# A change to a kernel

A Trainium2 kernel in raw Bass. Each change is traced through the code before it is run; then its result is given, and at the end why.

## The inputs

From the reference program:

~~~python
kernel_name = 'mk_macaron_d1_jaxref_r2_a0cfcf'
_drawn_inputs = setup_inputs
def setup_inputs(seed: int=0):
    np.random.seed(seed)
    _w = jnp.asarray
    def _L0_attn_setup():
        import jax, jax.numpy as jnp
        import numpy as np
        import math
        B, T, E = (1, 1024, 512)
        H = 16
        D = E // H
        L = 64
        key = jax.random.key(seed)
        ks = jax.random.split(key, 7)
        s = lambda fan: 1.0 / math.sqrt(fan)
        return {'hidden_states': jax.random.normal(ks[0], (B, T, E), dtype=jnp.float32), 'Wq': jax.random.normal(ks[1], (E, E), dtype=jnp.float32) * s(E), 'Wk_down': jax.random.normal(ks[2], (L, E), dtype=jnp.float32) * s(E), 'Wv_down': jax.random.normal(ks[3], (L, E), dtype=jnp.float32) * s(E), 'q_to_latent': jax.random.normal(ks[4], (H, D, L), dtype=jnp.float32) * s(D), 'v_up': jax.random.normal(ks[5], (H, L, D), dtype=jnp.float32) * s(L), 'Wout': jax.random.normal(ks[6], (E, E), dtype=jnp.float32) * s(E)}
    _L0_attn_in = _L0_attn_setup()
    def _L0_ffn_setup():
        import jax, jax.numpy as jnp
        import numpy as np
        CAPACITY_RATIO = 0.75
        key = jax.random.key(seed)
        k1, k2, k3 = jax.random.split(key, 3)
        B, L, D = (4, 4096, 512)
        x = jax.random.normal(k1, (B, L, D), dtype=jnp.float32)
        w_router = jax.random.normal(k2, (D,), dtype=jnp.float32) * 0.02
        w_block = jax.random.normal(k3, (D, D), dtype=jnp.float32) * 0.02
        return {'x': x, 'w_router': w_router, 'w_block': w_block}
    _L0_ffn_in = _L0_ffn_setup()
    _d = {'L0_attn_hidden_states': _L0_attn_in['hidden_states'], 'L0_attn_Wq': _L0_attn_in['Wq'], 'L0_attn_Wk_down': _L0_attn_in['Wk_down'], 'L0_attn_Wv_down': _L0_attn_in['Wv_down'], 'L0_attn_q_to_latent': _L0_attn_in['q_to_latent'], 'L0_attn_v_up': _L0_attn_in['v_up'], 'L0_attn_Wout': _L0_attn_in['Wout'], 'L0_ffn_w_router': _L0_ffn_in['w_router'], 'L0_ffn_w_block': _L0_ffn_in['w_block']}
    _x0 = _d['L0_attn_hidden_states']
    _d['L0_attn_hidden_states'] = jax.random.normal(jax.random.fold_in(jax.random.key(seed), 1), (8, 1024, 512), dtype=_x0.dtype)
    del _x0
    return _d
def setup_inputs(seed=0):
    import zlib
    import numpy as np
    out = dict(_drawn_inputs(seed))
    spreads = {}
    factors = {}
    for name, (base, spread) in spreads.items():
        noise = np.random.default_rng([zlib.crc32(name.encode()), seed]).standard_normal(out[name].shape)
        drawn = base * np.exp(spread * noise) if base else spread * noise
        out[name] = jnp.asarray(drawn.astype(out[name].dtype))
    for name, factor in factors.items():
        out[name] = (out[name] * factor).astype(out[name].dtype)
    return out
~~~

## The kernel

This version passes the check below. Parts that the changes do not touch are left out, as marked.

~~~python
from contextlib import ExitStack
import concourse.bass as bass
from concourse import mybir
F32 = mybir.dt.float32
F32R = mybir.dt.float32r
BF16 = mybir.dt.bfloat16
ACT = mybir.ActivationFunctionType
ALU = mybir.AluOpType
AX_X = mybir.AxisListType.X
P = 128
BANK = 512
EPS = 1e-5
CAPACITY = 0.75
FAR = -1e30
LEAD = 19
SLOTS = 6
def macaron(nc, x, w_q, w_lat, w_qk, w_vu, w_out, w_router, w_block, scratch_q, scratch_o, out):
    B, T, E = x.shape
    L, HD = w_qk.shape
    DH = 32
    NT = T // P
    NK = E // P
    NQ = HD // P
    HQ = P // DH
    NC = T // BANK
    TC = NT // NC
    KEEP = max(1, int(T * CAPACITY))
    SCALE = float(L) ** -0.5
    assert 2 * L == P and HD == E and (NT, NK, NQ, NC, TC) == (8, 4, 4, 2, 4)
    ROWS = 3 * DH
    STACK = 16 * 3
    USES = HQ * 2 * (1 + 2)
    RAW = 16 * (4 + 3 * NK)
    CONSTS = 7
    CHUNKS = tuple(reversed(range(NC)))
    maxima = []
    for g in range(NQ):
        maxima += [("MX", g, i, (h,)) for i in range(TC, NT) for h in range(HQ)] + [("XT", g, 1)]
        maxima += [("MX", g, i, (2 * p, 2 * p + 1)) for i in range(TC) for p in range(2)] + [("XT", g, 0)]
    uses = [(g, c, jp, h) for g in range(NQ) for c in CHUNKS for jp in range(2 * (c + 1)) for h in range(HQ)]
    steps = [(g, c, jp) for g in range(NQ) for c in CHUNKS for jp in range(2 * (c + 1))]
    fill = [("V", 0), ("V", 1), ("V", 2), ("V", 3), ("K", 1, 1), ("KD", 1, 1), ("Q", 2, 1), ("QST", 1, 1), ("QD", 1, 1),
            ("V", 4), ("V", 5), ("K", 1, 0), ("KD", 1, 0), ("Q", 2, 0), ("QST", 1, 0), ("QD", 1, 0),
            ("V", 6), ("V", 7), ("Q", 3, 1), ("Q", 3, 0)]
    sched = [("Q", 0, 1), ("Q", 0, 0), ("K", 0, 1), ("KD", 0, 1), ("QST", 0, 1), ("QD", 0, 1), ("Q", 1, 1),
             ("K", 0, 0), ("KD", 0, 0), ("QST", 0, 0), ("QD", 0, 0), ("Q", 1, 0)]
    at = 0
    for u in range(len(uses)):
        g, r = u // USES, u % USES
        if g + 2 < NQ:
            sched += {USES - 6: [("K", g + 2, 1), ("KD", g + 2, 1)], USES - 4: [("QST", g + 2, 1), ("QD", g + 2, 1)],
                      USES - 2: [("K", g + 2, 0)]}.get(r, [])
        if 1 <= g < NQ - 1:
            sched += {0: [("KD", g + 1, 0)], 3: [("QST", g + 1, 0), ("QD", g + 1, 0)]}.get(r, [])
        upto = min(len(maxima), -(-(u + LEAD) * len(maxima) // len(uses)))
        while at < upto:
            sched.append(maxima[at])
            if u == 0 and fill:
                sched.append(fill.pop(0))
            at += 1
        if u == 0:
            sched += fill
        sched.append(("S", u))
        if u % HQ == 1 and u > HQ:
            sched.append(("PV", u // HQ - 1))
        if u % HQ == 3 and u > HQ:
            sched.append(("DEN", u // HQ - 1))
    last = len(steps) - 1
    sched += [("PV", last), ("DEN", last)]
    uses_of_m = [e for e in sched if e[0] in ("K", "MX", "XT")]
    m_index = {e: n + 1 for n, e in enumerate(uses_of_m)}
    N_M = len(uses_of_m)
    q_order = [e[1:] for e in sched if e[0] == "Q"]
    def order_of(g, c):
        return NC * g + CHUNKS.index(c) + 1
    def width(c, j):
        return BANK - max(0, P * j - BANK * c)
    def diagonal(u):
        g, c, jp, h = uses[u]
        return 2 * jp >= TC * c
# ... lines 81 to 86 left out
    with ExitStack() as ctx:
        def sb(name, shape, dt=F32, stack=ctx):
            return stack.enter_context(nc.sbuf_tensor(name, shape, dt))
        def sem(name):
            return ctx.enter_context(nc.semaphore(name))
# ... lines 92 to 95 left out
        wkv_h, wkv_l = sb("wkv_h", [P, HD], F32R), sb("wkv_l", [P, HD], F32R)
        wr_h, wr_l = sb("wr_h", [P, NK], F32R), sb("wr_l", [P, NK], F32R)
        ident = sb("ident", [P, P])
        ident_b = sb("ident_b", [P, P], BF16)
        mask_b = sb("mask_b", [P, P], BF16)
# ... lines 101 to 110 left out
        n_eq = sb("n_eq", [P, NT])
        sel = sb("sel", [P, NT])
        rest = sb("rest", [P, NT])
        gain = sb("gain", [P, NT])
        shift = sb("shift", [P, NT])
        mx = sb("mx", [P, NC, HQ, TC])
        mxt = sb("mxt", [HQ * TC, P], F32R)
        acc_sb = sb("acc_sb", [P, BANK])
        ht = sb("ht", [P, NQ, T])
        lat_h, lat_l = sb("lat_h", [P, T], F32R), sb("lat_l", [P, T], F32R)
        with ExitStack() as turn:
            nt_h, nt_l = sb("nt_h", [P, NK, T], F32R, turn), sb("nt_l", [P, NK, T], F32R, turn)
        pr = sb("pr", [P, SLOTS, 2 * BANK])
        dsum = sb("dsum", [P, HQ, BANK])
        with ExitStack() as turn:
            act_out = sb("act_out", [P, NT, E], F32, turn)
        v_sb = sb("v_sb", [P, NT, HD])
        with ExitStack() as turn:
            norm = sb("norm", [P, 4, E], F32, turn)
        kst_h, kst_l = sb("kst_h", [P, BANK], F32R), sb("kst_l", [P, BANK], F32R)
        qst_h, qst_l = sb("qst_h", [P, BANK], F32R), sb("qst_l", [P, BANK], F32R)
        ks = sb("ks", [P, 2, NC, HQ, BANK], F32R)
# ... lines 133 to 136 left out
        qs = sb("qs", [P, 2, NC, HQ, BANK], F32R)
# ... lines 138 to 146 left out
        def ps(name, banks):
            return ctx.enter_context(nc.psum_tensor(name, [P, banks * BANK], F32))
        score = [ps("score0", 2), ps("score1", 2)]
        mxp = ps("mxp", 2)
        acc, den = ps("acc", 1), ps("den", 1)
        turned = [score[0][:, 0:BANK], score[0][:, BANK:2 * BANK]]
        prod = [score[1][:, 0:BANK], score[1][:, BANK:2 * BANK]]
        vbank = [acc, den]
        raw_in, split, scr_out = sem("raw_in"), sem("split"), sem("scr_out")
        pool_init, consts = sem("pool_init"), sem("consts")
        loop_sems = []
        def lsem(name):
            s = sem(name)
            loop_sems.append(s)
            return s
# ... lines 162 to 165 left out
        sc_done, srow_ready, scol_done, scol_ready = lsem("sc_done"), lsem("srow_ready"), lsem("scol_done"), lsem("scol_ready")
        z_done, gelu_ready, x1_ready = lsem("z_done"), lsem("gelu_ready"), lsem("x1_ready")
        lat_done, lath_ready, latl_ready = lsem("lat_done"), lsem("lath_ready"), lsem("latl_ready")
        q_done, q_ready, v_done, v_ready = lsem("q_done"), lsem("q_ready"), lsem("v_done"), lsem("v_ready")
        kh_ready, qh_ready, ql_ready = lsem("kh_ready"), lsem("qh_ready"), lsem("ql_ready")
        k_stack, q_stack, m_stack = lsem("k_stack"), lsem("q_stack"), lsem("m_stack")
        m_done, m_free = lsem("m_done"), lsem("m_free")
        s_done, exp_ready, mask_ready, sum_ready = lsem("s_done"), lsem("exp_ready"), lsem("mask_ready"), lsem("sum_ready")
        pv_done, den_done, bank_free, heads_ready = lsem("pv_done"), lsem("den_done"), lsem("bank_free"), lsem("heads_ready")
        oh_ready, ol_ready, o_done = lsem("oh_ready"), lsem("ol_ready"), lsem("o_done")
        dve_step, arrived = lsem("dve_step"), lsem("arrived")
        go, passed = sem("go"), sem("passed")
        first, final = loop_sems[0].num, loop_sems[-1].num
        assert [s.num for s in loop_sems] == list(range(first, final + 1)) and passed.num == go.num + 1
        block = ctx.enter_context(nc.Block())
        def end_of_sequence(eng):
            eng.sem_inc(arrived, 1)
            eng.wait_ge(go, 1)
            eng.sem_inc(passed, 1)
        @block.sync
        def _(sp):
# ... lines 187 to 201 left out
            with sp.Fori(0, B) as b:
# ... lines 203 to 206 left out
                def stack(dst, order, signal):
                    for r, src in enumerate(order):
                        sp.dma_start(dst[r * DH:(r + 1) * DH, :, :].bitcast(F32), src[:].bitcast(F32)).then_inc(signal, 16)
                sp.wait_ge(x1_ready, NT)
                for e in sched:
                    if e[0] in ("KD", "QD"):
                        g, c = e[1:]
                        if g >= 2:
                            sp.wait_ge(s_done, USES * (g - 2) + (USES if c == 0 else 4 * HQ))
                        if e[0] == "KD":
                            sp.wait_ge(m_free, m_index[("K", g, c)])
# ... lines 218 to 246 left out
        def _(pool):
            nc.gpsimd.memset(ident[:], 0.0).then_inc(pool_init, 1)
            nc.gpsimd.memset(ident_b[:], 0.0).then_inc(pool_init, 1)
            nc.gpsimd.memset(mask_b[:], 0.0).then_inc(pool_init, 1)
            nc.gpsimd.memset(earlier[:], 1.0).then_inc(pool_init, 1)
            nc.gpsimd.memset(ones[:], 1.0).then_inc(consts, 1)
            nc.gpsimd.memset(half[:], -0.5).then_inc(consts, 1)
            pool.wait_ge(pool_init, 4)
            for m in (ident, ident_b):
                nc.gpsimd.affine_select(out=m[:], in_=m[:], compare_op=ALU.not_equal, fill=1.0, base=0,
                                        pattern=[[-1, P]], channel_multiplier=1).then_inc(consts, 1)
            nc.gpsimd.affine_select(out=mask_b[:], in_=mask_b[:], compare_op=ALU.is_ge, fill=FAR, base=0,
                                    pattern=[[-1, P]], channel_multiplier=1).then_inc(consts, 1)
            nc.gpsimd.affine_select(out=earlier[:], in_=earlier[:], compare_op=ALU.is_gt, fill=0.0, base=T - P,
                                    pattern=[[-1, T]], channel_multiplier=1).then_inc(consts, 1)
            pool.wait_ge(consts, CONSTS)
            with pool.Fori(0, B):
                def rstd_of(s):
                    for c in range(NC):
                        k = slice(TC * c, TC * (c + 1))
                        pool.wait_ge(var_ready, NC * s + c + 1)
                        nc.gpsimd.tensor_tensor(rstd[:, k], var[:, k], half[:, k], ALU.pow).then_inc(rstd_ready, 1)
                rstd_of(0)
                rstd_of(1)
                for e in sched:
                    if e[0] == "QST":
                        g, c = e[1:]
                        pool.wait_ge(qh_ready, order_of(g, c))
                        nc.gpsimd.tensor_tensor(qst_l[:], ht[:, g, c * BANK:(c + 1) * BANK], qst_h[:].bitcast(F32),
                                                ALU.subtract).then_inc(ql_ready, 1)
                    elif e[0] == "S":
                        u = e[1]
                        g, c, jp, h = uses[u]
                        w0, w1 = width(c, 2 * jp), width(c, 2 * jp + 1)
                        slot = pr[:, u % SLOTS, :]
                        pool.wait_ge(exp_ready, u + 1)
                        if u >= HQ:
                            pool.wait_ge(den_done, u // HQ)
                        if diagonal(u):
                            tri = slot[:, 0:2 * w0].rearrange("p (a b) -> p a b", a=2)[:, :, 0:P]
                            nc.gpsimd.affine_select(out=tri, in_=tri, compare_op=ALU.is_ge, fill=0.0, base=0,
                                                    pattern=[[0, 2], [1, P]], channel_multiplier=-1
                                                    ).then_inc(mask_ready, 1)
                            pool.wait_ge(mask_ready, masks_upto[u + 1])
                            nc.gpsimd.tensor_copy(dsum[:, h, 0:P], slot[:, 0:P]).then_inc(sum_ready, 1)
                        nc.gpsimd.tensor_tensor(dsum[:, h, w0 - w1:w0], slot[:, w0 - w1:w0], slot[:, w0:w0 + w1], ALU.add
                                                ).then_inc(sum_ready, 1)
                rstd_of(2)
                end_of_sequence(pool)
        @block.scalar
        def _(act):
            act.wait_ge(raw_in, RAW)
            for n, (dst, raw) in enumerate(weight_parts_h):
                if n == 5:
                    act.wait_ge(scr_out, 32)
                nc.scalar.activation(dst, raw, ACT.Copy).then_inc(split, 1)
                act.wait_ge(split, 2 * n + 2)
            act.wait_ge(consts, CONSTS)
            with act.Fori(0, B):
                def normalise(s, tiles):
                    for i in tiles:
                        n = NT * s + i
                        src = xin if s == 0 else x1
                        act.wait_ge(nmr_ready, NC * s + i // TC + 1)
                        if n >= 4:
                            act.wait_ge(turn_done, n - 3)
                        if s == 2 and i == 0:
                            act.wait_ge(q_stack, STACK * NQ * NC)
                            act.wait_ge(k_stack, STACK * NQ * NC)
                        nc.scalar.activation(norm[:, i % 4, :], src[:, i, :], ACT.Identity, bias=nmr[:, i:i + 1],
                                             scale=rstd[:, i:i + 1]).then_inc(norm_ready, 1)
                def turned_high(s, tiles):
                    for i in tiles:
                        n = NT * s + i
                        act.wait_ge(turn_done, n + 1)
                        if s == 1:
                            act.wait_ge(z_done, i + 1)
                        if s == 2:
                            act.wait_ge(o_done, i + 1)
                        nc.scalar.activation(nt_h[:, :, P * i:P * (i + 1)],
                                             turned[i % 2].rearrange("p (k t) -> p k t", k=NK), ACT.Copy
                                             ).then_inc(nth_ready, 1)
                def score_row(f, c):
                    act.wait_ge(sc_done, NC * f + c + 1)
                    nc.scalar.activation(srow[:, c * BANK:(c + 1) * BANK], mxp[:, c * BANK:(c + 1) * BANK], ACT.Copy
                                         ).then_inc(srow_ready, 1)
                def gelu(f, tiles):
                    for i in tiles:
                        act.wait_ge(z_done, NT * f + i + 1)
                        nc.scalar.activation(act_out[:, i, :], prod[i % 2], ACT.Gelu_apprx_tanh).then_inc(gelu_ready, 1)
                def first_half(s):
                    for i in range(TC):
                        turned_high(s, [i])
                        normalise(s, [TC + i])
# ... lines 341 to 355 left out
                for e in sched:
                    if e[0] == "Q":
                        g, c = e[1:]
                        n = q_order.index((g, c))
                        act.wait_ge(q_done, n + 1)
                        nc.scalar.activation(ht[:, g, c * BANK:(c + 1) * BANK], prod[n % 2], ACT.Copy).then_inc(q_ready, 1)
                    elif e[0] == "K":
                        g, c = e[1:]
                        act.wait_ge(m_done, m_index[e])
                        if order_of(g, c) > 1:
                            act.wait_ge(k_stack, STACK * (order_of(g, c) - 1))
                        nc.scalar.activation(kst_h[:], mxp[:, 0:BANK], ACT.Copy).then_inc(kh_ready, 1)
                    elif e[0] == "QST":
                        g, c = e[1:]
                        act.wait_ge(q_ready, q_order.index((g, c)) + 1)
                        if order_of(g, c) > 1:
                            act.wait_ge(q_stack, STACK * (order_of(g, c) - 1))
                        nc.scalar.activation(qst_h[:], ht[:, g, c * BANK:(c + 1) * BANK], ACT.Copy).then_inc(qh_ready, 1)
                    elif e[0] == "S":
                        u = e[1]
                        g, c, jp, h = uses[u]
                        w0, w1 = width(c, 2 * jp), width(c, 2 * jp + 1)
                        if u == 0:
                            act.wait_ge(q_done, NQ * NC)
                        act.wait_ge(s_done, u + 1)
                        if u >= SLOTS:
                            act.wait_ge(pv_done, (u - SLOTS) // HQ + 1)
                            act.wait_ge(sum_ready, sums_upto[u - SLOTS + 1])
                        nc.scalar.activation(pr[:, u % SLOTS, 0:w0 + w1], score[u % 2][:, BANK - w0:BANK + w1], ACT.Exp,
                                             scale=SCALE).then_inc(exp_ready, 1)
                act.wait_ge(heads_ready, NQ * NC)
                for c in range(NC):
                    for g in range(NQ):
                        nc.scalar.activation(nt_h[:, g, c * BANK:(c + 1) * BANK], ht[:, g, c * BANK:(c + 1) * BANK],
                                             ACT.Copy).then_inc(oh_ready, 1)
                normalise(2, range(TC))
                first_half(2)
                act.wait_ge(s_done, USES * NQ)
                score_row(1, 0)
                turned_high(2, range(TC, NT))
                score_row(1, 1)
                act.wait_ge(pv_done, len(steps))
                gelu(1, range(NT))
                end_of_sequence(act)
        @block.tensor
        def _(pe):
            pe.wait_ge(consts, CONSTS)
            pe.wait_ge(split, 2 * len(weight_parts_h))
            def passes(o, a, b, n, a_cols, b_cols, rows=slice(0, P)):
                terms = [(a[0], b[0]), (a[0], b[1]), (a[1], b[0])]
                for k in range(n):
                    for t, (lhs, rhs) in enumerate(terms):
                        m = pe.matmul(o, a_cols(lhs, k), b_cols(rhs, k), start=(k == 0 and t == 0),
                                      stop=(k == n - 1 and t == 2))
                return m
            with pe.Fori(0, B):
                nt = (nt_h, nt_l)
                def turn_tiles(s, tiles):
                    for i in tiles:
                        n = NT * s + i
                        pe.wait_ge(norm_ready, n + 1)
                        if s == 2 and i < 2:
                            pe.wait_ge(exp_ready, USES * NQ)
                        elif n >= 2:
                            pe.wait_ge(ntl_ready, n - 1)
                        for k in range(NK):
                            m = pe.transpose(turned[i % 2][:, k * P:(k + 1) * P], norm[:, i % 4, k * P:(k + 1) * P], ident[:])
                        m.then_inc(turn_done, 1)
                def scores(f, c):
                    pe.wait_ge(ntl_ready, NT * 2 * f + TC * (c + 1))
                    if f == 1:
                        pe.wait_ge(m_free, N_M)
                    passes(mxp[:, c * BANK:(c + 1) * BANK], (wr_h, wr_l), nt, NK,
                           lambda w, k: w[:, k:k + 1].broadcast_to([P, P]),
                           lambda t, k: t[:, k, c * BANK:(c + 1) * BANK]).then_inc(sc_done, 1)
                def ffn(f):
# ... lines 432 to 438 left out
                    for i in range(NT):
# ... lines 440 to 443 left out
                        passes(prod[i % 2], nt, (wb_h, wb_l), NK, lambda t, k: t[:, k, P * i:P * (i + 1)],
                               lambda w, k: w[:, k, :]).then_inc(z_done, 1)
                turn_tiles(0, range(TC))
                scores(0, 0)
# ... lines 448 to 450 left out
                for c in range(NC):
                    turn_tiles(1, range(TC * c, TC * (c + 1)))
                    pe.wait_ge(ntl_ready, NT + TC * (c + 1))
                    passes(mxp[:, c * BANK:(c + 1) * BANK], (wlat_h, wlat_l), nt, NK, lambda w, k: w[:, k, :],
                           lambda t, k: t[:, k, c * BANK:(c + 1) * BANK]).then_inc(lat_done, 1)
                for e in sched:
                    if e[0] == "Q":
# ... lines 458 to 463 left out
                        passes(prod[n % 2], (w2_h, w2_l), nt, NK, lambda w, k: w[:, k, P * g:P * (g + 1)],
                               lambda t, k: t[:, k, c * BANK:(c + 1) * BANK]).then_inc(q_done, 1)
                    elif e[0] == "V":
                        i = e[1]
                        if i < 2:
                            pe.wait_ge(scol_ready, 1)
                        else:
                            pe.wait_ge(v_ready, i - 1)
                        pe.wait_ge(latl_ready, NC)
                        passes(vbank[i % 2][:], (lat_h, lat_l), (wkv_h, wkv_l), 1, lambda t, k: t[L:P, P * i:P * (i + 1)],
                               lambda w, k: w[L:P, :]).then_inc(v_done, 1)
                    elif e[0] == "K":
                        g, c = e[1:]
                        if m_index[e] == 1:
                            pe.wait_ge(latl_ready, NC)
                        else:
                            pe.wait_ge(m_free, m_index[e] - 1)
                        passes(mxp[:, 0:BANK], (wkv_h, wkv_l), (lat_h, lat_l), 1, lambda w, k: w[0:L, P * g:P * (g + 1)],
                               lambda t, k: t[0:L, c * BANK:(c + 1) * BANK]).then_inc(m_done, 1)
                    elif e[0] == "MX":
                        g, i, heads = e[1:]
                        pe.wait_ge(m_free, m_index[e] - 1)
                        tc = i // TC
                        if (i % TC, heads[0]) == (0, 0):
                            pe.wait_ge(k_stack, STACK * NC * (g + 1))
                            pe.wait_ge(q_stack, STACK * order_of(g, tc))
                        for n, h in enumerate(heads):
                            lhs = qs[0:ROWS, g % 2, tc, h, P * (i % TC):P * (i % TC + 1)]
                            keys = P * (i + 1)
                            for c in range(NC):
                                w = min(BANK, keys - BANK * c)
                                if w <= 0:
                                    continue
                                own = BANK * (n + c)
                                ends = keys == BANK * c + w
                                pe.matmul(mxp[:, own:own + w], lhs, ks[0:ROWS, g % 2, c, h, 0:w],
                                          start=True, stop=not ends, skip_group_check=True)
                                if ends:
                                    m = pe.matmul(mxp[:, own + w - P:own + w], ident_b[:], mask_b[:], start=False, stop=True,
                                                  skip_group_check=True)
                        m.then_inc(m_done, 1)
                    elif e[0] == "XT":
                        g, c = e[1:]
                        pe.wait_ge(m_free, m_index[e] - 1)
                        pe.transpose(mxp[0:HQ * TC, 0:P], mx[:, c, :, :].rearrange("p h i -> p (h i)"), ident[:]
                                     ).then_inc(m_done, 1)
                    elif e[0] == "S":
                        u = e[1]
                        g, c, jp, h = uses[u]
                        if u == 0:
                            pe.wait_ge(ntl_ready, 2 * NT)
                        elif u == 1:
                            pe.wait_ge(q_ready, NQ * NC)
                        else:
                            pe.wait_ge(exp_ready, u - 1)
                        if (jp, h) == (0, 0):
                            pe.wait_ge(m_stack, 16 * order_of(g, c))
                        for n in range(2):
                            j = 2 * jp + n
                            w = width(c, j)
                            own = BANK - w if n == 0 else BANK
                            m = pe.matmul(score[u % 2][:, own:own + w], ks[0:ROWS + 1, g % 2, j // TC, h, P * (j % TC):P * (j % TC + 1)],
                                          qs[0:ROWS + 1, g % 2, c, h, BANK - w:BANK], start=True, stop=True)
                        m.then_inc(s_done, 1)
                    elif e[0] == "PV":
                        q = e[1]
                        g, c, jp = steps[q]
                        pe.wait_ge(exp_ready, HQ * (q + 1))
                        pe.wait_ge(mask_ready, masks_upto[HQ * (q + 1)])
                        if q == 0:
                            pe.wait_ge(v_ready, NT)
                        if jp == 0 and order_of(g, c) > 1:
                            pe.wait_ge(bank_free, order_of(g, c) - 1)
                        w0 = width(c, 2 * jp)
                        for n in range(2):
                            j = 2 * jp + n
                            w = width(c, j)
                            for h in range(HQ):
                                slot = (HQ * q + h) % SLOTS
                                m = pe.matmul(acc[h * DH:(h + 1) * DH, BANK - w:BANK],
                                              v_sb[:, j, P * g + DH * h:P * g + DH * (h + 1)],
                                              pr[:, slot, n * w0:n * w0 + w], start=(j == 0), stop=(j == TC * (c + 1) - 1),
                                              skip_group_check=True)
                        m.then_inc(pv_done, 1)
                    elif e[0] == "DEN":
                        q = e[1]
                        g, c, jp = steps[q]
                        pe.wait_ge(sum_ready, sums_upto[HQ * (q + 1)])
                        w0 = width(c, 2 * jp)
                        for h in range(HQ):
# ... lines 554 to 556 left out
                pe.wait_ge(w2_in, 32)
                pe.wait_ge(exp_ready, USES * NQ)
                for i in range(NT):
                    pe.wait_ge(ol_ready, NQ * (i // TC + 1))
                    if i >= 2:
                        pe.wait_ge(x1_ready, NT + i - 1)
                    passes(prod[i % 2], nt, (w2_h, w2_l), NK, lambda t, k: t[:, k, P * i:P * (i + 1)],
                           lambda w, k: w[:, k, :]).then_inc(o_done, 1)
                turn_tiles(2, range(TC))
                scores(1, 0)
# ... lines 567 to 571 left out
        def _(dve):
            nc.vector.memset(ks[ROWS:ROWS + 1].rearrange("p b c h t -> p (b c h t)").bitcast(F32), -1.0).then_inc(consts, 1)
            for n, ((high, raw), low) in enumerate(zip(weight_parts_h, weight_parts_l)):
                dve.wait_ge(split, 2 * n + 1)
                nc.vector.tensor_tensor(low, raw, high.bitcast(F32), ALU.subtract).then_inc(split, 1)
            dve.wait_ge(consts, CONSTS)
            with dve.Fori(0, B):
                count = [0]
                def step(ins):
                    count[0] += 1
                    ins.then_inc(dve_step, 1)
                def settled():
                    dve.wait_ge(dve_step, count[0])
                def statistics(s, c):
                    tiles = range(TC * c, TC * (c + 1))
                    k = slice(TC * c, TC * (c + 1))
                    if s == 0:
                        dve.wait_ge(x_in[c], 16)
                    else:
                        dve.wait_ge(x1_ready, NT * (s - 1) + TC * (c + 1))
# ... lines 592 to 601 left out
                def turned_low(s, tiles):
                    for i in tiles:
                        dve.wait_ge(nth_ready, NT * s + i + 1)
                        cols = slice(P * i, P * (i + 1))
                        nc.vector.tensor_tensor(nt_l[:, :, cols], turned[i % 2].rearrange("p (k t) -> p k t", k=NK),
                                                nt_h[:, :, cols].bitcast(F32), ALU.subtract).then_inc(ntl_ready, 1)
# ... lines 608 to 636 left out
                def combine(f, tiles):
                    for i in tiles:
                        dve.wait_ge(gelu_ready, NT * f + i + 1)
                        nc.vector.scalar_tensor_tensor(out=x1[:, i, :], in0=act_out[:, i, :], scalar=sel[:, i:i + 1],
                                                       in1=x1[:, i, :], op0=ALU.mult, op1=ALU.add).then_inc(x1_ready, 1)
# ... lines 642 to 649 left out
                for c in range(NC):
                    turned_low(1, halves[c])
                    cols = slice(c * BANK, (c + 1) * BANK)
                    dve.wait_ge(lath_ready, c + 1)
                    nc.vector.tensor_tensor(lat_l[:, cols], mxp[:, cols], lat_h[:, cols].bitcast(F32), ALU.subtract
                                            ).then_inc(latl_ready, 1)
                for e in sched:
                    if e[0] == "V":
                        i = e[1]
                        dve.wait_ge(v_done, i + 1)
                        nc.vector.tensor_copy(v_sb[:, i, :], vbank[i % 2][:]).then_inc(v_ready, 1)
                    elif e[0] == "K":
                        dve.wait_ge(kh_ready, order_of(*e[1:]))
                        nc.vector.tensor_tensor(kst_l[:], mxp[:, 0:BANK], kst_h[:].bitcast(F32), ALU.subtract
                                                ).then_inc(m_free, 1)
                    elif e[0] == "MX":
                        g, i, heads = e[1:]
                        c, keys = i // TC, P * (i + 1)
                        dve.wait_ge(m_done, m_index[e])
                        if len(heads) == 2:
                            nc.vector.tensor_reduce(mx[:, c, heads[0]:heads[1] + 1, i % TC],
                                                    mxp[:].rearrange("p (h s) -> p h s", h=2)[:, :, 0:keys],
                                                    AX_X, ALU.max).then_inc(m_free, 1)
                        else:
                            nc.vector.tensor_reduce(mx[:, c, heads[0], i % TC:i % TC + 1], mxp[:, 0:keys],
                                                    AX_X, ALU.max).then_inc(m_free, 1)
                    elif e[0] == "XT":
                        g, c = e[1:]
                        dve.wait_ge(m_done, m_index[e])
                        if order_of(g, c) > 1:
                            dve.wait_ge(m_stack, 16 * (order_of(g, c) - 1))
                        nc.vector.tensor_copy(mxt[:], mxp[0:HQ * TC, 0:P]).then_inc(m_free, 1)
                    elif e[0] == "DEN":
                        q = e[1]
                        g, c, jp = steps[q]
                        if jp < 2 * c + 1:
                            continue
                        heads = ht[:, g, c * BANK:(c + 1) * BANK]
                        dve.wait_ge(ql_ready, order_of(g, c))
                        dve.wait_ge(pv_done, q + 1)
                        step(nc.vector.tensor_copy(acc_sb[:], acc[:]))
                        dve.wait_ge(den_done, q + 1)
                        nc.vector.tensor_copy(heads, den[:]).then_inc(bank_free, 1)
                        dve.wait_ge(bank_free, order_of(g, c))
                        step(nc.vector.reciprocal(heads, heads))
                        settled()
                        nc.vector.tensor_tensor(heads, acc_sb[:], heads, ALU.mult).then_inc(heads_ready, 1)
                        dve.wait_ge(heads_ready, order_of(g, c))
                for c in range(NC):
                    cols = slice(c * BANK, (c + 1) * BANK)
                    for g in range(NQ):
                        dve.wait_ge(oh_ready, NQ * c + g + 1)
                        nc.vector.tensor_tensor(nt_l[:, g, cols], ht[:, g, cols], nt_h[:, g, cols].bitcast(F32),
                                                ALU.subtract).then_inc(ol_ready, 1)
                for c in range(NC):
                    for i in halves[c]:
                        dve.wait_ge(o_done, i + 1)
                        nc.vector.tensor_tensor(x1[:, i, :], prod[i % 2], x1[:, i, :], ALU.add).then_inc(x1_ready, 1)
                    statistics(2, c)
# ... lines 709 to 712 left out
def kernel(**inputs):
# ... lines 714 to 718 left out
    latent, width = q_to_latent.shape[2], q_to_latent.shape[1]
    def interleaved(w):
        return w.reshape(w.shape[0], -1, P // width, width).transpose(0, 1, 3, 2).reshape(w.shape)
# ... lines 722 to 733 left out
    aps = {name: nc.dram_tensor(f"{name}_dram", a.shape, F32, kind="ExternalInput").ap() for name, a in arrays.items()}
    e = x.shape[2]
    scratch = [nc.dram_tensor(f"scratch_{n}", (2, P, e // P, e), F32, kind="Internal").ap() for n in "qo"]
    result = nc.dram_tensor("out_dram", x.shape, F32, kind="ExternalOutput").ap()
# ... lines 738 to 741 left out
~~~

## The check

Each version is built for the chip and then run in the instruction-level simulator with its race detector on. The run must end, and the outputs must be finite and agree with the reference within bounds. A version can fail by a data race, a semaphore race, a deadlock, NaN or inf, wrong values, a read of memory that it has not written, or a refusal by the build. The simulator fills memory that was never written with NaN and refuses most reads of bytes that still belong to an earlier tile.

## Change 1, to the kernel above

~~~diff
--- before.py
+++ after.py
@@ -12,7 +12,7 @@
 EPS = 1e-5
 CAPACITY = 0.75
 FAR = -1e30
-LEAD = 19
+START, RUN = 4, 15
 SLOTS = 6
 def macaron(nc, x, w_q, w_lat, w_qk, w_vu, w_out, w_router, w_block, scratch_q, scratch_o, out):
     B, T, E = x.shape
@@ -35,15 +35,25 @@
     CHUNKS = tuple(reversed(range(NC)))
     maxima = []
     for g in range(NQ):
-        maxima += [("MX", g, i, (h,)) for i in range(TC, NT) for h in range(HQ)] + [("XT", g, 1)]
-        maxima += [("MX", g, i, (2 * p, 2 * p + 1)) for i in range(TC) for p in range(2)] + [("XT", g, 0)]
+        for c in CHUNKS:
+            for i in range(TC * c, TC * (c + 1)):
+                for kc in range(c + 1):
+                    together = BANK // (min(TC, i + 1 - TC * kc) * P)
+                    together = 1 if together == 1 else 2 if together < 4 else 4
+                    maxima += [("MX", g, i, kc, tuple(range(h, h + together))) for h in range(0, HQ, together)]
+            maxima.append(("XT", g, c))
+    per_quad = len(maxima) // NQ
+    later = maxima.index(("XT", 0, 1)) + 1
+    def maxima_due(u):
+        g, r = divmod(u - START + USES, USES)
+        part = later * (r + 1) // RUN if r < RUN else later + (per_quad - later) * (r + 1 - RUN) // (USES - RUN)
+        return min(len(maxima), per_quad * g + part)
     uses = [(g, c, jp, h) for g in range(NQ) for c in CHUNKS for jp in range(2 * (c + 1)) for h in range(HQ)]
     steps = [(g, c, jp) for g in range(NQ) for c in CHUNKS for jp in range(2 * (c + 1))]
-    fill = [("V", 0), ("V", 1), ("V", 2), ("V", 3), ("K", 1, 1), ("KD", 1, 1), ("Q", 2, 1), ("QST", 1, 1), ("QD", 1, 1),
-            ("V", 4), ("V", 5), ("K", 1, 0), ("KD", 1, 0), ("Q", 2, 0), ("QST", 1, 0), ("QD", 1, 0),
-            ("V", 6), ("V", 7), ("Q", 3, 1), ("Q", 3, 0)]
-    sched = [("Q", 0, 1), ("Q", 0, 0), ("K", 0, 1), ("KD", 0, 1), ("QST", 0, 1), ("QD", 0, 1), ("Q", 1, 1),
-             ("K", 0, 0), ("KD", 0, 0), ("QST", 0, 0), ("QD", 0, 0), ("Q", 1, 0)]
+    fill = [("V", 4), ("V", 5), ("V", 6), ("K", 1, 1), ("KD", 1, 1), ("V", 7), ("Q", 2, 1), ("QST", 1, 1), ("QD", 1, 1),
+            ("K", 1, 0), ("KD", 1, 0), ("Q", 2, 0), ("QST", 1, 0), ("QD", 1, 0), ("Q", 3, 1), ("Q", 3, 0)]
+    sched = [("K", 0, 1), ("KD", 0, 1), ("Q", 0, 1), ("QST", 0, 1), ("QD", 0, 1), ("Q", 0, 0), ("K", 0, 0), ("KD", 0, 0),
+             ("Q", 1, 1), ("QST", 0, 0), ("QD", 0, 0), ("Q", 1, 0), ("V", 0), ("V", 1), ("V", 2), ("V", 3)]
     at = 0
     for u in range(len(uses)):
         g, r = u // USES, u % USES
@@ -52,7 +62,7 @@
                       USES - 2: [("K", g + 2, 0)]}.get(r, [])
         if 1 <= g < NQ - 1:
             sched += {0: [("KD", g + 1, 0)], 3: [("QST", g + 1, 0), ("QD", g + 1, 0)]}.get(r, [])
-        upto = min(len(maxima), -(-(u + LEAD) * len(maxima) // len(uses)))
+        upto = maxima_due(u)
         while at < upto:
             sched.append(maxima[at])
             if u == 0 and fill:
@@ -61,12 +71,10 @@
         if u == 0:
             sched += fill
         sched.append(("S", u))
-        if u % HQ == 1 and u > HQ:
-            sched.append(("PV", u // HQ - 1))
-        if u % HQ == 3 and u > HQ:
-            sched.append(("DEN", u // HQ - 1))
+        if u > HQ:
+            sched += {1: [("PV", u // HQ - 1, 0)], 2: [("PV", u // HQ - 1, 1)], 3: [("DEN", u // HQ - 1)]}.get(u % HQ, [])
     last = len(steps) - 1
-    sched += [("PV", last), ("DEN", last)]
+    sched += [("PV", last, 0), ("PV", last, 1), ("DEN", last)]
     uses_of_m = [e for e in sched if e[0] in ("K", "MX", "XT")]
     m_index = {e: n + 1 for n, e in enumerate(uses_of_m)}
     N_M = len(uses_of_m)
@@ -114,6 +122,7 @@
         gain = sb("gain", [P, NT])
         shift = sb("shift", [P, NT])
         mx = sb("mx", [P, NC, HQ, TC])
+        mx_part = sb("mx_part", [P, NC, HQ, TC])
         mxt = sb("mxt", [HQ * TC, P], F32R)
         acc_sb = sb("acc_sb", [P, BANK])
         ht = sb("ht", [P, NQ, T])
@@ -152,6 +161,7 @@
         turned = [score[0][:, 0:BANK], score[0][:, BANK:2 * BANK]]
         prod = [score[1][:, 0:BANK], score[1][:, BANK:2 * BANK]]
         vbank = [acc, den]
+        mbank = [mxp[:, 0:BANK], mxp[:, BANK:2 * BANK]]
         raw_in, split, scr_out = sem("raw_in"), sem("split"), sem("scr_out")
         pool_init, consts = sem("pool_init"), sem("consts")
         loop_sems = []
@@ -169,7 +179,7 @@
         q_done, q_ready, v_done, v_ready = lsem("q_done"), lsem("q_ready"), lsem("v_done"), lsem("v_ready")
         kh_ready, qh_ready, ql_ready = lsem("kh_ready"), lsem("qh_ready"), lsem("ql_ready")
         k_stack, q_stack, m_stack = lsem("k_stack"), lsem("q_stack"), lsem("m_stack")
-        m_done, m_free = lsem("m_done"), lsem("m_free")
+        m_done, m_free, max_whole = lsem("m_done"), lsem("m_free"), lsem("max_whole")
         s_done, exp_ready, mask_ready, sum_ready = lsem("s_done"), lsem("exp_ready"), lsem("mask_ready"), lsem("sum_ready")
         pv_done, den_done, bank_free, heads_ready = lsem("pv_done"), lsem("den_done"), lsem("bank_free"), lsem("heads_ready")
         oh_ready, ol_ready, o_done = lsem("oh_ready"), lsem("ol_ready"), lsem("o_done")
@@ -284,11 +294,12 @@
                             pool.wait_ge(den_done, u // HQ)
                         if diagonal(u):
                             tri = slot[:, 0:2 * w0].rearrange("p (a b) -> p a b", a=2)[:, :, 0:P]
+                            nc.gpsimd.affine_select(out=dsum[:, h, 0:P], in_=slot[:, 0:P], compare_op=ALU.is_ge, fill=0.0,
+                                                    base=0, pattern=[[1, P]], channel_multiplier=-1).then_inc(sum_ready, 1)
                             nc.gpsimd.affine_select(out=tri, in_=tri, compare_op=ALU.is_ge, fill=0.0, base=0,
                                                     pattern=[[0, 2], [1, P]], channel_multiplier=-1
                                                     ).then_inc(mask_ready, 1)
                             pool.wait_ge(mask_ready, masks_upto[u + 1])
-                            nc.gpsimd.tensor_copy(dsum[:, h, 0:P], slot[:, 0:P]).then_inc(sum_ready, 1)
                         nc.gpsimd.tensor_tensor(dsum[:, h, w0 - w1:w0], slot[:, w0 - w1:w0], slot[:, w0:w0 + w1], ALU.add
                                                 ).then_inc(sum_ready, 1)
                 rstd_of(2)
@@ -364,7 +375,7 @@
                         act.wait_ge(m_done, m_index[e])
                         if order_of(g, c) > 1:
                             act.wait_ge(k_stack, STACK * (order_of(g, c) - 1))
-                        nc.scalar.activation(kst_h[:], mxp[:, 0:BANK], ACT.Copy).then_inc(kh_ready, 1)
+                        nc.scalar.activation(kst_h[:], mbank[m_index[e] % 2], ACT.Copy).then_inc(kh_ready, 1)
                     elif e[0] == "QST":
                         g, c = e[1:]
                         act.wait_ge(q_ready, q_order.index((g, c)) + 1)
@@ -474,38 +485,34 @@
                                lambda w, k: w[L:P, :]).then_inc(v_done, 1)
                     elif e[0] == "K":
                         g, c = e[1:]
-                        if m_index[e] == 1:
-                            pe.wait_ge(latl_ready, NC)
-                        else:
-                            pe.wait_ge(m_free, m_index[e] - 1)
-                        passes(mxp[:, 0:BANK], (wkv_h, wkv_l), (lat_h, lat_l), 1, lambda w, k: w[0:L, P * g:P * (g + 1)],
+                        pe.wait_ge(latl_ready, NC)
+                        if m_index[e] > 2:
+                            pe.wait_ge(m_free, m_index[e] - 2)
+                        passes(mbank[m_index[e] % 2], (wkv_h, wkv_l), (lat_h, lat_l), 1, lambda w, k: w[0:L, P * g:P * (g + 1)],
                                lambda t, k: t[0:L, c * BANK:(c + 1) * BANK]).then_inc(m_done, 1)
                     elif e[0] == "MX":
-                        g, i, heads = e[1:]
-                        pe.wait_ge(m_free, m_index[e] - 1)
+                        g, i, kc, heads = e[1:]
                         tc = i // TC
-                        if (i % TC, heads[0]) == (0, 0):
+                        pe.wait_ge(m_free, m_index[e] - 2)
+                        if (i % TC, kc, heads[0]) == (0, 0, 0):
                             pe.wait_ge(k_stack, STACK * NC * (g + 1))
                             pe.wait_ge(q_stack, STACK * order_of(g, tc))
+                        w = min(BANK, P * (i + 1) - BANK * kc)
+                        ends = kc == tc
+                        bank = mbank[m_index[e] % 2]
                         for n, h in enumerate(heads):
-                            lhs = qs[0:ROWS, g % 2, tc, h, P * (i % TC):P * (i % TC + 1)]
-                            keys = P * (i + 1)
-                            for c in range(NC):
-                                w = min(BANK, keys - BANK * c)
-                                if w <= 0:
-                                    continue
-                                own = BANK * (n + c)
-                                ends = keys == BANK * c + w
-                                pe.matmul(mxp[:, own:own + w], lhs, ks[0:ROWS, g % 2, c, h, 0:w],
-                                          start=True, stop=not ends, skip_group_check=True)
-                                if ends:
-                                    m = pe.matmul(mxp[:, own + w - P:own + w], ident_b[:], mask_b[:], start=False, stop=True,
-                                                  skip_group_check=True)
+                            m = pe.matmul(bank[:, n * w:(n + 1) * w], qs[0:ROWS, g % 2, tc, h, P * (i % TC):P * (i % TC + 1)],
+                                          ks[0:ROWS, g % 2, kc, h, 0:w], start=True, stop=not ends, skip_group_check=True)
+                            if ends:
+                                m = pe.matmul(bank[:, (n + 1) * w - P:(n + 1) * w], ident_b[:], mask_b[:], start=False, stop=True,
+                                              skip_group_check=True)
                         m.then_inc(m_done, 1)
                     elif e[0] == "XT":
                         g, c = e[1:]
                         pe.wait_ge(m_free, m_index[e] - 1)
-                        pe.transpose(mxp[0:HQ * TC, 0:P], mx[:, c, :, :].rearrange("p h i -> p (h i)"), ident[:]
+                        if c == 1:
+                            pe.wait_ge(max_whole, g + 1)
+                        pe.transpose(mbank[m_index[e] % 2][0:HQ * TC, 0:P], mx[:, c, :, :].rearrange("p h i -> p (h i)"), ident[:]
                                      ).then_inc(m_done, 1)
                     elif e[0] == "S":
                         u = e[1]
@@ -526,25 +533,25 @@
                                           qs[0:ROWS + 1, g % 2, c, h, BANK - w:BANK], start=True, stop=True)
                         m.then_inc(s_done, 1)
                     elif e[0] == "PV":
-                        q = e[1]
+                        q, n = e[1:]
                         g, c, jp = steps[q]
                         pe.wait_ge(exp_ready, HQ * (q + 1))
                         pe.wait_ge(mask_ready, masks_upto[HQ * (q + 1)])
                         if q == 0:
                             pe.wait_ge(v_ready, NT)
-                        if jp == 0 and order_of(g, c) > 1:
+                        if (jp, n) == (0, 0) and order_of(g, c) > 1:
                             pe.wait_ge(bank_free, order_of(g, c) - 1)
                         w0 = width(c, 2 * jp)
-                        for n in range(2):
-                            j = 2 * jp + n
-                            w = width(c, j)
-                            for h in range(HQ):
-                                slot = (HQ * q + h) % SLOTS
-                                m = pe.matmul(acc[h * DH:(h + 1) * DH, BANK - w:BANK],
-                                              v_sb[:, j, P * g + DH * h:P * g + DH * (h + 1)],
-                                              pr[:, slot, n * w0:n * w0 + w], start=(j == 0), stop=(j == TC * (c + 1) - 1),
-                                              skip_group_check=True)
-                        m.then_inc(pv_done, 1)
+                        j = 2 * jp + n
+                        w = width(c, j)
+                        for h in range(HQ):
+                            slot = (HQ * q + h) % SLOTS
+                            m = pe.matmul(acc[h * DH:(h + 1) * DH, BANK - w:BANK],
+                                          v_sb[:, j, P * g + DH * h:P * g + DH * (h + 1)],
+                                          pr[:, slot, n * w0:n * w0 + w], start=(j == 0), stop=(j == TC * (c + 1) - 1),
+                                          skip_group_check=True)
+                        if n == 1:
+                            m.then_inc(pv_done, 1)
                     elif e[0] == "DEN":
                         q = e[1]
                         g, c, jp = steps[q]
@@ -660,25 +667,27 @@
                         nc.vector.tensor_copy(v_sb[:, i, :], vbank[i % 2][:]).then_inc(v_ready, 1)
                     elif e[0] == "K":
                         dve.wait_ge(kh_ready, order_of(*e[1:]))
-                        nc.vector.tensor_tensor(kst_l[:], mxp[:, 0:BANK], kst_h[:].bitcast(F32), ALU.subtract
+                        nc.vector.tensor_tensor(kst_l[:], mbank[m_index[e] % 2], kst_h[:].bitcast(F32), ALU.subtract
                                                 ).then_inc(m_free, 1)
                     elif e[0] == "MX":
-                        g, i, heads = e[1:]
-                        c, keys = i // TC, P * (i + 1)
+                        g, i, kc, heads = e[1:]
+                        c, w = i // TC, min(BANK, P * (i + 1) - BANK * kc)
                         dve.wait_ge(m_done, m_index[e])
-                        if len(heads) == 2:
-                            nc.vector.tensor_reduce(mx[:, c, heads[0]:heads[1] + 1, i % TC],
-                                                    mxp[:].rearrange("p (h s) -> p h s", h=2)[:, :, 0:keys],
-                                                    AX_X, ALU.max).then_inc(m_free, 1)
-                        else:
-                            nc.vector.tensor_reduce(mx[:, c, heads[0], i % TC:i % TC + 1], mxp[:, 0:keys],
-                                                    AX_X, ALU.max).then_inc(m_free, 1)
+                        if heads[0] == 0 and kc == 0 and i % TC == 0 and order_of(g, c) > 2:
+                            dve.wait_ge(m_done, m_index[("XT", g - 1, c)])
+                        hs = slice(heads[0], heads[-1] + 1)
+                        place = mx[:, c, hs, i % TC] if c == 0 else mx_part[:, kc, hs, i % TC]
+                        nc.vector.tensor_reduce(place, mbank[m_index[e] % 2][:, 0:len(heads) * w].rearrange(
+                            "p (h s) -> p h s", h=len(heads)), AX_X, ALU.max).then_inc(m_free, 1)
+                        if c == 1 and i == NT - 1 and kc == 1 and heads[-1] == HQ - 1:
+                            dve.wait_ge(m_free, m_index[e])
+                            nc.vector.tensor_tensor(mx[:, c], mx_part[:, 0], mx_part[:, 1], ALU.max).then_inc(max_whole, 1)
                     elif e[0] == "XT":
                         g, c = e[1:]
                         dve.wait_ge(m_done, m_index[e])
                         if order_of(g, c) > 1:
                             dve.wait_ge(m_stack, 16 * (order_of(g, c) - 1))
-                        nc.vector.tensor_copy(mxt[:], mxp[0:HQ * TC, 0:P]).then_inc(m_free, 1)
+                        nc.vector.tensor_copy(mxt[:], mbank[m_index[e] % 2][0:HQ * TC, 0:P]).then_inc(m_free, 1)
                     elif e[0] == "DEN":
                         q = e[1]
                         g, c, jp = steps[q]
~~~

### Trace

1. Hunks in order.
   - `LEAD` goes; `START, RUN = 4, 15` arrive.
   - `maxima` is rebuilt as (g, i, kc, heads), with `maxima_due`; `fill` and the opening of `sched` are reordered.
   - PV is split into two entries per step.
   - `mx_part` (SBUF, 2·4·4·4 = 128 B per partition), `mbank` (the two banks of `mxp`) and the semaphore `max_whole` are added.
   - Pool: the copy into `dsum` becomes an `affine_select` placed before the masking.
   - K on ACT, PE and DVE uses `mbank[m_index[e] % 2]`; the PE waits for K and MX become `m_index[e] - 2`.
   - MX and XT use alternating banks; on DVE the c = 1 maxima are combined by a `tensor_tensor`.

2. Counts. For c = 1, kc = 0 has w = 512, together 1: 4 entries for each of 4 rows, 16. For kc = 1, w = 128, 256, 384, 512 gives together 4, 2, 1, 1, so 1+2+4+4 = 11. With XT, `later` = 28. For c = 0, 11 plus XT is 12, so `per_quad` = 40 and `len(maxima)` = 160. USES = 24.

3. Do the maxima come in time? u = 0: divmod(20, 24) = (0, 20), part = 28 + 12·6//9 = 36, so XT(0,1) precedes S(0). u = 3: r = 23, part 40, so XT(0,0) is out; its first user is S(16). Quad g+1 starts at r = 4 of quad g; XT(g,1) comes at u = 24g−6 and XT(g,0) at 24g+3, needed at 24g and 24g+16. At u = 75 all 160 are out. Closed by `if (jp, h) == (0, 0)` with its `m_stack` wait.

4. Are K and Q stacked before MX(2) starts at u = 28? KD(2,0) stands at u = 24 and QST/QD(2,0) at u = 27. KD(2,0) waits for `s_done` 24, whose scores S(0..23) are earlier on PE. Quad 3 has the same distance: u = 52 against 48 and 51. Quad 1 starts at u = 4, after the whole fill. No MX stands before its producer.

5. Can a restacking overwrite operands of MX? KD(2,1) at u = 18 overwrites `ks[.., 0, 1, ..]`. MX(0) ended by u = 3, and KD waits `m_free >= m_index[("K", g, c)]`, so those reductions, hence their matmuls, are done. S(0..15), the c = 1 readers, are covered by `s_done` 16.

6. The reordered opening. K(0,1) has index 1 and `mbank[1]`; K(0,0) has index 2 and `mbank[0]`. Both banks held the latents; `pe.wait_ge(latl_ready, NC)` follows DVE's last read of both, and DVE itself waited `lath_ready`. ACT's K(0,0) waits `k_stack` 48, served by KD(0,1), earlier on SP. QST(0,0) waits for QD(0,1), also earlier. Q order remains (0,1), (0,0), (1,1), (1,0), (2,1)…; V order remains 0…7. The Q lines on PE are partly left out and no index they use alters.

7. Alternating banks. Entry n writes bank n % 2 after `m_free >= n - 2`. DVE makes every `m_free` increment in schedule order, one per K, MX or XT, so entry n−2, the previous owner, has been read. Meanwhile DVE or ACT may read entry n−1 in the other bank. For K, ACT reads first and DVE only after `kh_ready`; its `m_free` follows both. The Trainium skill's PSUM page makes different banks safe and the same bank × quadrant a collision; no pair here shares a bank.

8. Do packed heads spoil accumulation? Row i = 4, kc = 1: four heads, w = 128, columns 0–511 of one bank. Head 0 writes with `start=True`, then its mask adds with `start=False`; only then does head 1 start. That start clears the whole bank's bits, by the PSUM page, but head 0 is finished and its data stays. Head 1's mask finds its own bits set. Width 256 with two heads also fills exactly 512. For kc = 0 of c = 1 no mask is issued, right since those keys are all earlier.

9. Who writes `mx_part` and `mx`? For c = 1, kc 0 and 1 × i % 4 × four heads write all of `mx_part`. The last entry, i = 7, kc = 1, heads (3,), triggers `dve.wait_ge(m_free, m_index[e])`, reached by its own reduction, before the combining op; that closes the same-engine read-after-write. `max_whole` rises once per quad and XT waits `g + 1`. For c = 0, XT's `m_index - 1` covers the eleven direct writes. Overwriting `mx_part` in the next quad comes after DVE's XT wait on `m_done`, which follows `max_whole`. Overwriting `mx` is held by the same kind of wait.

10. Operands. The reduce sees `[P, heads, w]` in one bank and writes `[P, heads]`; the combine has two SBUF inputs, both from partition 0. XT slices 16 × 128 of a bank. `max_whole` is created through `lsem`, so it lies inside the asserted contiguous range that is reset. At the end `scores(1, c)` waits `m_free` N_M, so both banks are free.

11. Split PV: does a cycle close? PV(q,1) alone raises `pv_done`. It stands after S(4q+6). ACT's S(4q+6) is the first to need it: (4q+6−6)//4+1 = q+1. PE reaches PV(q,1) after S(4q+6), which wants only `exp_ready` 4q+5, met by S(4q+4). PV itself wants `exp_ready` 4q+4 and masks to use 4q+3; Pool's uses there need `den_done` q, from DEN(q−1) after S(4q+3). At u = 18, K on ACT lies behind S(17), which needs PV(2,1) after S(14). No cycle. The last step appends both halves and DEN.

12. Accumulation in `acc`: `start` still at j = 0 and n = 0 precedes n = 1. Heads lie in separate quadrants, and MX or S between the halves writes other banks, so it does not touch the bits. `(jp, n) == (0, 0)` keeps the `bank_free` wait before the first overwrite.

13. Pool. The first `affine_select` reads the raw `slot[:, 0:P]` and writes `dsum[:, h, 0:P]`; pattern `[[1, P]]` with multiplier −1 keeps column ≥ partition, the triangle of the masking op. The second rewrites `tri`, which includes those bytes, with no wait between: is that a race? It is write-after-read on one engine with identical partitions. The GPSIMD page says each Q7 core starts N+1 only after its share of N, and its warning concerns partitions of another core; neither applies across cores here. Then the add reads masked columns w0… behind `mask_ready` and writes `dsum` from 128 on (w0−w1 = 128), disjoint from 0:P. `sum_ready` still rises twice per diagonal use.

14. What the race detector demands for such a pair is not shown. DVE's `heads_ready` wait after its multiply also separates a later `acc_sb` write from that read, so the authors sometimes wait there; that is no proof one is needed. The machine's order is sound.

15. Weighing: bank order, stack timing, maxima and PV close by quoted waits. The riskiest new access is the in-place mask after an unwaited read of the slot, closed by per-core order on the same partitions. The 128 B of `mx_part` is a minor unknown. The forecast is a pass.

Verdict before the run: it passes the check (chance of passing: 77 in 100).

### Result

The version failed with a data race.

~~~text
RaceCondition: Single-core race (core 0)
WRITE(pr) without proper synchronization with prior op READ(pr) which is Pool instruction #33, but this WRITE is only synchronized with Pool instructions through #32.
Prior Instruction I-262 :  PL TensorScalarAffineSelect wait:S[den_done]>=2 out=[dt.float32@dsum_set:[[2048, 128], [1, 128]]] in=[R[Pool_zero], dt.float32@pr_set+2048:[[6144, 128], [1, 128]]] base=0 pattern=[[1, 128]] channel_multiplier=-1 compare_op=AluOpType.is_ge fill_value=nan  update:S[sum_ready]++1
Current Instruction I-263 :  PL TensorScalarAffineSelect out=[dt.float32@pr_set+2048:[[6144, 128], [512, 2], [1, 128]]] in=[R[Pool_zero], dt.float32@pr_set+2048:[[6144, 128], [512, 2], [1, 128]]] base=0 pattern=[[0, 2], [1, 128]] channel_multiplier=-1 compare_op=AluOpType.is_ge fill_value=nan  update:S[mask_ready]++1
~~~

## Trying a fix

Steps 13 and 14 discuss this pair and let it pass, where the check wants a wait. The prior line, I-262, is the change's new `affine_select`, Pool instruction #33: it reads `slot[:, 0:P]` and raises `sum_ready`. The current line, I-263, masks `tri` over those bytes and is synchronized only through #32. Offset 2048 is slot 2 and `den_done` 2 fits u = 8, the first diagonal use, h = 0. Before the change the copy into `dsum` came after the masking and its `mask_ready` wait; moving that read forward set the fault off. To keep the new order, the repair must have Pool await the read's completion before it masks. Each diagonal use raises `sum_ready` twice, so the first raise makes `sums_upto[u + 1] - 1`. Waiting there keeps the new order and adds no semaphore. The combining op on DVE already waits for its reductions.

~~~diff
--- before.py
+++ after.py
@@ -297,4 +297,5 @@
                             nc.gpsimd.affine_select(out=dsum[:, h, 0:P], in_=slot[:, 0:P], compare_op=ALU.is_ge, fill=0.0,
                                                     base=0, pattern=[[1, P]], channel_multiplier=-1).then_inc(sum_ready, 1)
+                            pool.wait_ge(sum_ready, sums_upto[u + 1] - 1)
                             nc.gpsimd.affine_select(out=tri, in_=tri, compare_op=ALU.is_ge, fill=0.0, base=0,
                                                     pattern=[[0, 2], [1, P]], channel_multiplier=-1
~~~

The wait is met by the `affine_select` just issued and by earlier Pool increments alone, so it closes the write-after-read and cannot close a cycle. The second `sum_ready` increment follows it in Pool's order. The definition of `sums_upto` is left out; its other uses make it likely a running count that includes both increments. The main risk is a second fault hidden behind this early stop, in the alternating banks or the split PV, though their waits hold on recount. Chance of passing: 83 in 100.

The patched version passed the check.

The pass bears out the cause: waiting for the read's increment before the mask satisfies the check. The patched version was not run on a chip. The patch cures the reported race with real order and gives up only the overlap of the two selects in each diagonal use. The cause states `sums_upto[u + 1] - 1` flatly, though the definition of `sums_upto` is left out; the forecast's "likely" is the fitting strength.

## Why change 1 failed

The rule comes from the message: for this race detector, program order on Pool does not order a write after an earlier read of the same bytes. Before the change, the `mask_ready` wait stood between the mask and the copy.

Only the checker objects. Both operands start at partition 0 and span 128, and the Trainium skill's GPSIMD page has each Q7 core finish its share before starting the next instruction. No chip run is shown.

The trace in hindsight. Step 13 met the exact pair, "with no wait between: is that a race?", and closed it with the per-core order of the chip. That answers for the silicon, while the check also runs a race detector. Step 14 then admitted that the detector's demand was unknown and still let the verdict rest on "The machine's order is sound".

The printed code gave evidence. The passing kernel put `pool.wait_ge(mask_ready, masks_upto[u + 1])` between the mask and the `tensor_copy` that shares its bytes. DVE ends each DEN that it does not skip with `dve.wait_ge(heads_ready, order_of(g, c))` before the next `acc_sb` copy can overwrite what the multiply read: a same-engine write after a read, held by a wait. Step 14 cited that line and dismissed it.

The counts of 28, 40 and 160 entries recheck, and so do the PV waits; the patched version left both as they were and passed.

To carry over. When an edit puts a Pool read ahead of a Pool write of the same SBUF bytes, look for a semaphore wait before the write that covers the read's completion; per-core order on the chip does not satisfy this race detector.
